# A change to a kernel

A Trainium2 kernel in raw Bass. Each change is traced through the code before it is run; then its result is given, and at the end why.

## The inputs

From the reference program:

~~~python
kernel_name = 'mk_gnn_ffn_d2_gnn_r16_ad7b88'
~~~

The reference program's inputs, by name, type and shape:

~~~text
x: float32 [6250, 256]
src: int32 [100000]
dst: int32 [100000]
edge_weight: float32 [100000]
L0_gnn_W: float32 [256, 256]
L0_gnn_bias: float32 [256]
L0_gnn_gamma: float32 [256]
L0_gnn_beta: float32 [256]
L0_ffn_attention_mask: float32 [8, 1, 1, 256]
L0_ffn_wr: float32 [256, 1]
L0_ffn_br: float32 [1]
L0_ffn_w1: float32 [256, 1024]
L0_ffn_b1: float32 [1024]
L0_ffn_w2: float32 [1024, 256]
L0_ffn_b2: float32 [256]
L1_gnn_W1: float32 [256, 256]
L1_gnn_b1: float32 [256]
L1_gnn_W2: float32 [256, 256]
L1_gnn_b2: float32 [256]
L1_gnn_eps: float32 [1]
L1_gnn_offset: float32 [256]
L1_gnn_scale: float32 [256]
L1_ffn_Wr: float32 [256, 8]
L1_ffn_br: float32 [8]
L1_ffn_ln_g: float32 [8, 256]
L1_ffn_ln_b: float32 [8, 256]
L1_ffn_W1: float32 [8, 256, 1024]
L1_ffn_b1: float32 [8, 1024]
L1_ffn_W2: float32 [8, 1024, 256]
L1_ffn_b2: float32 [8, 256]
~~~

## The kernel

This version passes the check below. Parts that the changes do not touch are left out, as marked.

~~~python
from contextlib import ExitStack, contextmanager
import concourse.bass as bass
from concourse import mybir
ALU = mybir.AluOpType
ACT = mybir.ActivationFunctionType
AX = mybir.AxisListType
F32 = mybir.dt.float32
I32 = mybir.dt.int32
U32 = mybir.dt.uint32
F32R = mybir.dt.float32r
BF16 = mybir.dt.bfloat16
P = 128
D = 256
KD = D // P
N = 6250
NT = -(-N // P)
NLAST = N - (NT - 1) * P
E = 100000
# ... lines 19 to 25 left out
RUN = 8
# ... lines 27 to 30 left out
CHUNKS = (E + NT * (P - 1 + RUN - 1)) // P
TRASH = P * CHUNKS
RECORDS = TRASH + RUNS_D * P * RUN
GB = 16
GSEM = 4
STEPS = CHUNKS // GB
BANK = 512
GROUP = 7
GROUPS = NT // GROUP
TOPK = max(1, int(0.5 * N)) - 1
NE = 8
# ... lines 42 to 44 left out
MTILES = (2 * NT * P + NE * (MT - 1)) // MT
SC = MTILES * MT // P
MIN_PAIRS = 2 * NT * P // (2 * MT)
# ... lines 48 to 53 stand in the diff
        self.engine, self.sem, self.base, self.n = engine, sem, 0, 0
    def __call__(self, instruction):
        self.n += 1
        instruction.then_inc(self.sem, 1)
        self.engine.wait_ge(self.sem, self.base + self.n)
    @contextmanager
    def loop(self, first, last, per):
        start = self.base + self.n
        with self.engine.Fori(first, last) as i:
            self.base, self.n = (i - first) * per + start, 0
            yield i
            assert self.n == per, self.n
        self.base, self.n = start + (last - first) * per, 0
def wait(engine, sem, value):
    if not (isinstance(value, int) and value <= 0):
        engine.wait_ge(sem, value)
def build(nc, x, src, dst, edge_weight, g0_w, g0_bias, g0_gamma, g0_beta, f0_wr, f0_br, f0_w1, f0_b1, f0_w2, f0_b2,
          g1_w1, g1_b1, g1_w2, g1_b2, g1_eps, g1_offset, g1_scale, m_wr, m_br, m_g, m_b, m_w1, m_b1, m_w2, m_b2, out):
    dram = lambda name, shape, dt=F32: nc.dram_tensor(name, shape, dt, kind="Internal").ap()
    table = [dram("table0", (NT * P, D)), dram("table1", (NT * P, D))]
# ... lines 74 to 80 stand in the diff
    ctx = ExitStack()
    with ctx:
        def sem(name):
            return ctx.enter_context(nc.semaphore(name))
        def sb(name, shape, dt=F32, at=None):
            return (at or ctx).enter_context(nc.sbuf_tensor(name, shape, dt))
        s = Steps(nc.vector, sem("vector_step"))
        dma_open = sem("indirect_dma_open")
        psum = ctx.enter_context(nc.psum_tensor("psum", [P, 8, BANK], F32))
        X = sb("X", [P, NT + 1, D])
        ident = sb("ident", [P, P])
        columns = sb("columns", [P, P])
        before = sb("before", [P, P])
        ones = sb("ones", [P, P])
# ... lines 95 to 102 stand in the diff
        tile_pairs = sb("tile_pairs", [P, 1], I32)
        node_of = sb("node_of", [P, SC], I32)
        home_of = sb("home_of", [P, SC], I32)
        share_of = sb("share_of", [P, SC])
        wgt = sb("wgt", [P, NT])
# ... lines 108 to 112 left out
        def row(of, t):
            return of[:, bass.ds(t, 1), :].rearrange("p a d -> p (a d)")
        def group_rows(of, g):
            return of[:, bass.ts(g, GROUP), :]
        def each_group(body):
            for g in range(GROUPS):
                body(g, g, g > 0)
# ... lines 120 to 126 left out
        def row_stats(dve, steps, rows):
            with steps.loop(0, GROUPS, 1) as g:
                for m in range(GROUP):
                    ins = dve.bn_stats(row(stats, g * GROUP + m), row(rows, g * GROUP + m))
                steps(ins)
            row_moments(dve, steps)
        def row_moments(dve, steps):
            mean, var = moments[:, :, 0], moments[:, :, 1]
# ... lines 135 to 140 left out
        var_ready, root_ready = sem("var_ready"), sem("root_ready")
        def row_rstd(dve, steps, eps, n):
            dve.tensor_scalar(rstd[:], moments[:, :, 1], eps, None, ALU.add).then_inc(var_ready, 1)
            dve.wait_ge(root_ready, n)
            steps(dve.reciprocal(rstd[:], rstd[:]))
        def row_root(act, n):
            act.wait_ge(var_ready, n)
            act.activation(rstd[:], rstd[:], ACT.Sqrt).then_inc(root_ready, 1)
# ... lines 149 to 152 left out
        with ExitStack() as scope, nc.Block() as block:
# ... lines 154 to 213 left out
            permuted, across_kept, turned, rec_kept = (sem(w) for w in ("permuted", "across_kept", "records_turned", "rec_kept"))
            scattered = [sem("scattered0"), sem("scattered1")]
            scale_ready, xn_ready = sem("x_scale_ready"), sem("xn_ready")
            stored = [sem(f"xn_stored{u}") for u in range(4)]
# ... lines 218 to 419 left out
            def _(act):
# ... lines 421 to 423 left out
                for g in range(NG):
# ... lines 425 to 435 left out
                    for t in tiles_in(g):
                        if t >= 4:
                            act.wait_ge(stored[t % 4], 16 * (t // 4))
                        act.activation(xn[:, t % 4, :], row(X, t), ACT.Identity, bias=minus_mean[:, t:t + 1],
                                       scale=rstd[:, t:t + 1]).then_inc(xn_ready, 1)
            @block.tensor
            def _(pe):
# ... lines 443 to 478 left out
                def turn(g):
                    pe.wait_ge(across_kept, g + 1)
                    if g >= 1:
                        pe.wait_ge(rec_kept, g)
                    pe.transpose(psum[:, 4, 0:2 * SLOT_C], across[:, g % 2, :], ident[0:2 * SLOT_C, 0:2 * SLOT_C]).then_inc(turned, 1)
# ... lines 484 to 515 left out
        with ExitStack() as scope, nc.Block() as block:
# ... lines 517 to 520 left out
            turned, ends_made, weights_made, fields_out = (sem(w) for w in ("fields_turned", "ends_made", "weights_made", "fields_out"))
# ... lines 522 to 535 left out
            def _(pe):
                for b in range(7):
# ... lines 538 to 543 left out
                    if b in (3, 6):
                        ins.then_inc(turned, 1)
            @block.vector
            def _(dve):
                for h, (lo, hi) in enumerate(HALVES):
                    dve.wait_ge(turned, h + 1)
# ... lines 550 to 557 left out
            def _(act):
                for h, (lo, hi) in enumerate(HALVES):
                    act.wait_ge(turned, h + 1)
                    act.copy(weight[:, lo:hi], psum[:, 2 + h, 0:hi - lo]).then_inc(weights_made, 1)
        class FinishedTile:
            def __init__(self, here, name):
                self.rows = here("rows", [P, D])
                self.staged, self.turned = sem(name + "staged"), sem(name + "tile_turned")
            def stage(self, act, k, t):
                wait(act, self.turned, k)
                act.copy(self.rows[:], row(A, t)).then_inc(self.staged, 1)
            def turn(self, pe, k, bank_free, times):
                wait(pe, bank_free, times)
                pe.wait_ge(self.staged, k + 1)
                for i in range(KD):
                    ins = pe.transpose(psum[:, 7, i * P:(i + 1) * P], self.rows[:, i * P:(i + 1) * P], ident[:])
                ins.then_inc(self.turned, 1)
        class NodeRows:
            def __init__(self, here):
# ... lines 577 to 579 left out
                self.loaded = sem("g0_w_in")
                self.xt_out, self.across, self.made, self.made_out = (sem("g0_" + w) for w in ("xt_out", "across", "made", "made_out"))
                self.counted = sem("g0_counted")
            def load(self, sp):
                sp.dma_start(self.w[:], g0_w.rearrange("(k p) n -> p k n", p=P)).then_inc(self.loaded, 16)
            def turn(self, pe, k):
                self.tile.turn(pe, k, self.made_out, k)
            def keep_turned(self, act, k):
                act.wait_ge(self.tile.turned, k + 1)
                act.copy(self.xt[:].rearrange("p k n -> p (k n)"), psum[:, 7, 0:D]).then_inc(self.xt_out, 1)
# ... lines 590 to 604 left out
            def count_nodes(self, dve, t, nodes):
                for i in range(KD):
                    ins = dve.bn_stats(node_stats[:, i, bass.ds(t, 1), :].rearrange("p a s -> p (a s)"),
                                       psum[:, 7, D + i * P:D + i * P + nodes])
                ins.then_inc(self.counted, 1)
            def keep_result(self, act, k, t):
                act.wait_ge(self.made, k + 1)
# ... lines 612 to 621 stand in the diff
                self.xt, self.hidden = here("xt", [P, KD, P]), here("hidden", [P, KD, P])
                self.result, self.centred = here("result", [P, D]), here("centred", [P, D])
                self.stat, self.mean_var, self.root = here("stat", [P, 6]), here("mean_var", [P, 2]), here("root", [P, 1])
                self.loaded = sem("g1_params")
                self.xt_out = sem("g1_xt_out")
                self.hid, self.hid_out, self.made, self.made_out = (sem("g1_" + w) for w in ("hid", "hid_out", "made", "made_out"))
                self.var_ready, self.root_ready = sem("g1_var"), sem("g1_root")
                self.step, self.stat_open = sem("g1_tile_step"), sem("g1_stat_open")
            def load(self, sp):
                sp.dma_start(self.w1[:], g1_w1.rearrange("(k p) n -> p k n", p=P)).then_inc(self.loaded, 16)
                sp.dma_start(self.w2[:], g1_w2.rearrange("(k p) n -> p k n", p=P)).then_inc(self.loaded, 16)
                sp.dma_start(self.b1[:], g1_b1).then_inc(self.loaded, 16)
# ... lines 634 to 639 stand in the diff
                act.wait_ge(self.tile.turned, k + 1)
                act.copy(self.xt[:].rearrange("p k n -> p (k n)"), psum[:, 7, 0:D]).then_inc(self.xt_out, 1)
# ... lines 642 to 661 left out
            def root_of(self, act, k):
                act.wait_ge(self.var_ready, k + 1)
                act.activation(self.root[:], self.root[:], ACT.Sqrt).then_inc(self.root_ready, 1)
            def steps_of(self, dve, k, done):
                steps = Steps(dve, self.step)
                steps.base = k * self.PER_TILE + done
                return steps
            def centre(self, dve, k):
                done = self.steps_of(dve, k, 0)
                dve.wait_ge(self.made_out, k + 1)
                done(dve.bn_stats(self.stat[:], self.result[:]))
                dve.sem_inc(self.stat_open, 1)
                done(dve.bn_aggr(self.mean_var[:], self.stat[:]))
                done(dve.scalar_tensor_tensor(self.centred[:], self.result[:], self.mean_var[:, 0:1], self.scale[:],
                                              ALU.subtract, ALU.mult))
                dve.tensor_scalar(self.root[:], self.mean_var[:, 1:2], 1e-10, None, ALU.add).then_inc(self.var_ready, 1)
            def add(self, dve, k, t):
                done = self.steps_of(dve, k, 3)
# ... lines 680 to 685 stand in the diff
                    ins = dve.tensor_tensor(group_rows(X, g), group_rows(X, g), self.offset[:].unsqueeze(1).to_broadcast([P, GROUP, D]),
                                            ALU.add)
                s(ins)
        def order_finishes(dve):
            chunk_tile_n = chunk_tile[0:1, 0:CHUNKS].rearrange("a (n g) -> a n g", g=GB)[:, :, 0]
# ... lines 691 to 695 left out
            s(dve.scalar_tensor_tensor(complete[:], finished[:, 0:STEPS], -float(NT), complete[:], ALU.add, ALU.mult))
            s(dve.tensor_scalar(finish_tile[:, 0:STEPS], complete[:], float(NT), None, ALU.add))
            last = finished[:, STEPS:STEPS + 1]
            s(dve.tensor_scalar(last, last, float(NT - 1), None, ALU.min))
            s(dve.tensor_copy(finish_tile[:, STEPS:STEPS + 1], last))
# ... lines 701 to 707 stand in the diff
                here = lambda what, shape, dt=F32: sb(name + what, shape, dt, scope)
                got = here("got", [P, 2, GB, D])
                route = here("route", [P, 2, GB, P])
                added = sem(name + "added")
# ... lines 712 to 716 left out
                def tile_to_finish(n, engine):
                    return nc.values_load(finish_tile[0:1, n:n + 1], engines=(engine,), min_val=0, max_val=NT,
                                          skip_runtime_bounds_check_because="the order is clamped to the tiles")
                def left_over(engine, body):
                    first_left = engine.value_load(finish_tile[0:1, STEPS:STEPS + 1], min_val=0, max_val=NT - 1)
                    ahead = engine.value_load(finish_tile[0:1, STEPS + 1:STEPS + 2], min_val=FINISHES - (NT - 1), max_val=FINISHES)
                    with engine.Fori(first_left, NT) as t:
                        body(t + ahead, t)
                    return ahead + (NT - 1)
# ... lines 726 to 731 stand in the diff
                        u = n % 2
                        for g in range(GROUPS_OF):
                            if n >= 2:
                                pool.wait_ge(pairs_summed, ((n - 2) * GB + (g + 1) * GSEM) // 2)
                            pool.sem_inc(dma_open, 1)
# ... lines 737 to 742 left out
                def _(dve):
# ... lines 744 to 749 left out
                    def add_sums(n, g):
# ... lines 751 to 756 left out
                        for j in range(GSEM):
# ... lines 758 to 761 left out
                            dve.wait_ge(added, c + 1)
                            dve.tensor_tensor(to, to, sums_of(c), ALU.add).then_inc(added, 1)
# ... lines 764 to 770 left out
                    dve.engine_nop().then_inc(added, 1)
                    for n in range(STEPS):
                        for g in range(GROUPS_OF):
                            add_sums(n, g)
                            if not through_mlp and n >= 2 and g == 0:
                                tiles_of.count(dve, n - 2, tile_to_finish(n - 1, mybir.EngineType.DVE))
# ... lines 777 to 790 stand in the diff
                        last = left_over(dve, lambda k, t: tiles_of.count(dve, k, t))
                        dve.wait_ge(tiles_of.made_out, last + 1)
                        tiles_of.count_nodes(dve, NT - 1, NLAST)
                @block.tensor
                def _(pe):
                    pe.wait_ge(tiles_of.loaded, tiles_of.LOADS * 16 if through_mlp else 16)
                    for n in range(STEPS):
                        u = n % 2
                        for g in range(GROUPS_OF):
                            pe.wait_ge(routed, n * GROUPS_OF + g + 1)
                            pe.wait_ge(gathered[u][g], (uses + n // 2 + 1) * (16 * GSEM))
                            for j in range(g * GSEM, (g + 1) * GSEM):
                                c = n * GB + j
                                if c % 2 == 0 and c >= 2 * BANKS:
                                    pe.wait_ge(added, c - 2 * BANKS + 3)
                                ins = pe.matmul(sums_of(c), route[:, u, j, :], got[:, u, j, :], start=True, stop=True)
                                if c % 2 == 1:
# ... lines 808 to 823 stand in the diff
                            tiles_of.turn(pe, k)
                            tiles_of.first_product(pe, k)
                            tiles_of.second_product(pe, k)
                        left_over(pe, products)
                @block.scalar
                def _(act):
                    if through_mlp:
                        act.wait_ge(tiles_of.loaded, tiles_of.LOADS * 16)
                    for n in range(1, STEPS):
                        act.wait_ge(added, n * GB + 1)
                        t = tile_to_finish(n, mybir.EngineType.Activation)
                        tiles_of.tile.stage(act, n - 1, t)
# ... lines 836 to 862 stand in the diff
                            tiles_of.keep_result(act, k, t)
                        tiles_of.keep_result(act, FINISHES - 1, previous)
                        left_over(act, finish)
        aggregate(table[0], "g0_", False, source, local, weight)
        field_scope.close()
        class Turn:
            def __init__(self, name, scope, groups=2):
                self.ring = sb(name + "ring", [P, groups, GROUP, D], at=scope)
                self.ready, self.turned, self.out = sem(name + "ring_ready"), sem(name + "turned"), sem(name + "turned_out")
            def normalise(self, dve, g, u):
                for m in range(GROUP):
                    ins = normalise_tile(dve, self.ring[:, u, m, :], X, g * GROUP + m)
                ins.then_inc(self.ready, 1)
            def turn(self, pe, g, u, m, again):
                if m == 0:
                    pe.wait_ge(self.ready, g + 1)
                if again:
                    pe.wait_ge(self.out, g * GROUP + (m + 1 - GROUP))
                for k in range(KD):
                    ins = pe.transpose(psum[:, m, k * P:(k + 1) * P], self.ring[:, u, m, k * P:(k + 1) * P], ident[:])
                ins.then_inc(self.turned, 1)
        class TokenWeights:
            def __init__(self, scope):
# ... lines 886 to 892 left out
                self.loaded, self.high, self.low = sem("f0_weights"), sem("f0_weights_hi"), sem("f0_weights_lo")
            def load(self, sp):
                sp.dma_start(self.ht[:].rearrange("p (k n) -> p k n", k=KD), f0_w1.rearrange("(k p) n -> p k n", p=P)).then_inc(self.loaded, 16)
                sp.dma_start(self.w2[:].rearrange("p (k n) -> p k n", k=HB), f0_w2.rearrange("(k p) n -> p k n", p=P)).then_inc(self.loaded, 16)
                sp.dma_start(self.b1[:], f0_b1).then_inc(self.loaded, 16)
                sp.dma_start(self.b2[:], f0_b2.rearrange("(a n) -> a n", a=1)).then_inc(self.loaded, 16)
            def split_high(self, act):
                act.wait_ge(self.loaded, 64)
                act.copy(self.w1_hi[:], self.ht[:]).then_inc(self.high, 1)
                act.copy(self.w2_hi[:], self.w2[:]).then_inc(self.high, 1)
                act.copy(self.b2_hi[:], self.b2[:]).then_inc(self.high, 1)
                act.copy(self.ones_r[:], ones[0:1, :]).then_inc(self.high, 1)
            def split_low(self, pool):
                pool.wait_ge(self.high, 4)
                pool.tensor_tensor(self.w1_lo[:], self.ht[:], self.w1_hi[:], ALU.subtract).then_inc(self.low, 1)
                pool.tensor_tensor(self.w2_lo[:], self.w2[:], self.w2_hi[:], ALU.subtract).then_inc(self.low, 1)
                pool.tensor_tensor(self.b2_lo[:], self.b2[:], self.b2_hi[:], ALU.subtract).then_inc(self.low, 1)
# ... lines 910 to 913 left out
        with ExitStack() as scope, nc.Block() as block:
# ... lines 915 to 919 left out
            wr = here("wr", [P, D])
            scored = here("scored", [P, GROUP, D])
            turn = Turn("ln1_", scope)
            params = sem("bn_params")
# ... lines 924 to 926 left out
            def _(sp):
                for to, of in ((gamma, g0_gamma), (beta, g0_beta), (bias, g0_bias)):
                    sp.dma_start(to[:], of).then_inc(params, 16)
                sp.dma_start(wr[:], f0_wr.partition_broadcast(P)).then_inc(params, 16)
                sp.dma_start(f0_br_row[:], f0_br.partition_broadcast(P)).then_inc(params, 16)
                token.load(sp)
                sp.wait_ge(params, 80)
            @block.scalar
            def _(act):
                act.wait_ge(var_ready, 2)
                act.activation(root[:], root[:], ACT.Sqrt).then_inc(root_ready, 1)
                token.split_high(act)
                row_root(act, 3)
                def turn_out(g, u, again):
                    for m in range(GROUP):
                        act.wait_ge(turn.turned, g * GROUP + (m + 1))
                        act.copy(AT[:, :, bass.ds((g * GROUP + m) * P, P)], psum[:, m, 0:D].rearrange("p (k n) -> p k n", k=KD)
                                 ).then_inc(turn.out, 1)
                over_groups(act, turn_out)
            @block.gpsimd
            def _(pool):
                token.split_low(pool)
                def residual(g, u, again):
                    pool.wait_ge(turn.ready, g + 1)
                    pool.tensor_tensor(group_rows(X, g), group_rows(X, g), turn.ring[:, u, :, :], ALU.add).then_inc(ring_used, 1)
                over_groups(pool, residual)
            @block.tensor
            def _(pe):
# ... lines 955 to 960 left out
                pe.wait_ge(params, 80)
                over_groups(pe, lambda g, u, again: [turn.turn(pe, g, u, m, u or again) for m in range(GROUP)])
            @block.vector
            def _(dve):
# ... lines 965 to 967 left out
                dve.wait_ge(params, 80)
                dve.tensor_scalar(root[:], node_moments[:, :, 1], 1e-5, None, ALU.add).then_inc(var_ready, 1)
                s(dve.tensor_tensor(shift[:], node_moments[:, :, 0], bias[:], ALU.add))
                s(dve.tensor_tensor(shift[:], bias[:], shift[:], ALU.subtract))
                dve.wait_ge(root_ready, 2)
# ... lines 973 to 992 left out
                def normalise(g, u, again):
                    if again:
                        dve.wait_ge(turn.turned, g * GROUP - GROUP)
                        dve.wait_ge(ring_used, g - 1)
                    turn.normalise(dve, g, u)
                    dve.wait_ge(turn.ready, g + 1)
                    dve.tensor_tensor(scored[:], turn.ring[:, u, :, :], wr[:].unsqueeze(1).to_broadcast([P, GROUP, D]),
                                      ALU.mult).then_inc(score_step, 1)
                    dve.wait_ge(score_step, 2 * g + 1)
                    dve.tensor_reduce(wgt[:, bass.ts(g, GROUP)], scored[:], AX.X, ALU.add).then_inc(score_step, 1)
                    dve.wait_ge(score_step, 2 * g + 2)
                over_groups(dve, normalise)
                s(dve.tensor_scalar(wgt[:], wgt[:], f0_br_row[:, 0:1], None, ALU.add))
        class TopK:
            STEPS = 36
# ... lines 1008 to 1077 left out
        with ExitStack() as scope, nc.Block() as block:
# ... lines 1079 to 1111 left out
            def _(pe):
                def work(n, searching, part):
                    if part(1):
                        m, u = part(1)
                        pe.wait_ge(x_ready, m + 1)
                        for b in range(HB):
                            wait(pe, hid_out, m * HB + (b - 3))
# ... lines 1119 to 1125 left out
                    if part(0):
                        m, u = part(0)
                        pe.wait_ge(h_split, (m + 1) * 4)
                        for j in range(2):
                            wait(pe, made_out, 2 * m + (j - 1))
# ... lines 1131 to 1139 left out
            def _(act):
                def work(n, searching, part):
                    if part(2):
                        m, u = part(2)
                        wait(act, hid, HB * (m - 1))
                        act.copy(xt_hi[:, u, :, :], AT[:, :, bass.ts(m, MT)]).then_inc(x_hi_ready, 1)
                    if part(1):
                        m, u = part(1)
                        wait(act, made, 2 * (m - 1))
                        for q in range(4):
                            wait(act, h_split, 4 * (m - 1) + (q + 1))
# ... lines 1151 to 1156 left out
                            act.copy(ht_hi[:, u, of], ht[:, of]).then_inc(h_hi, 1)
# ... lines 1158 to 1166 left out
            def _(pool):
                def work(n, searching, part):
                    if part(2):
                        m, u = part(2)
                        pool.wait_ge(x_hi_ready, m + 1)
                        pool.tensor_tensor(xt_lo[:, u, :, :], AT[:, :, bass.ts(m, MT)], xt_hi[:, u, :, :],
                                           ALU.subtract).then_inc(x_ready, 1)
                    if part(1):
                        m, u = part(1)
                        for q in range(4):
                            of = slice(q * QUARTER, (q + 1) * QUARTER)
                            pool.wait_ge(h_hi, 4 * m + (q + 1))
                            pool.tensor_tensor(ht_lo[:, u, of], ht[:, of], ht_hi[:, u, of], ALU.subtract).then_inc(h_split, 1)
# ... lines 1180 to 1197 left out
        with ExitStack() as scope, nc.Block() as block:
# ... lines 1199 to 1201 left out
            stored = sem("t1_stored")
            turn = Turn("t1_", scope, GROUPS)
            table_rows = table[1].rearrange("(t p) d -> p t d", p=P)
            @block.sync
            def _(sp):
# ... lines 1207 to 1209 left out
                def store(g, u, again):
                    sp.wait_ge(turn.ready, g + 1)
                    sp.dma_start(table_rows[:, bass.ts(g, GROUP), :], turn.ring[:, u, :, :]).then_inc(stored, 16)
                each_group(store)
                sp.wait_ge(stored, 16 * GROUPS)
# ... lines 1215 to 1217 left out
            def _(act):
                row_root(act, 4)
                act.wait_ge(eps_ready, 1)
                def keep_own(g, u, again):
                    act.wait_ge(turn.ready, g + 1)
# ... lines 1223 to 1225 left out
            def _(dve):
# ... lines 1227 to 1229 left out
                each_group(lambda g, u, again: turn.normalise(dve, g, u))
        aggregate(table[1], "g1_", True, source, local, weight)
        field_scope.close()
        graph.close()
# ... lines 1234 to 1242 stand in the diff
            pick = here("pick", [P, NT])
            expo, total = here("expo", [P, NT, NE]), here("total", [P, NT])
            prob = here("prob", [P, NT, 2])
            sums = here("sums", [P, NE, C + 1])
# ... lines 1247 to 1256 left out
            node, node2 = here("node", [P, NT]), here("node2", [P, C])
            is_lo = here("is_lo", [P, 2, 2 * GROUP, P])
# ... lines 1259 to 1267 stand in the diff
            map_ready, map_out, map_in = sem("r_map_ready"), sem("r_map_out"), sem("r_map_in")
            is_hi_ready, hots_ready, fields_ready = sem("r_is_hi_ready"), sem("r_hots_ready"), sem("r_fields_ready")
# ... lines 1270 to 1287 stand in the diff
                sp.wait_ge(map_out, 16)
                sp.dma_start(expert[:], expert_row.rearrange("(a p) -> a p", a=1)).then_inc(map_in, 16)
# ... lines 1290 to 1305 stand in the diff
                act.activation(prob[:].rearrange("p t e -> p (t e)"), top[:].rearrange("p t e -> p (t e)"),
                               ACT.Exp).then_inc(exp_done, 1)
                def fill_fields(g, u, again):
# ... lines 1309 to 1311 left out
                    for c in range(2 * GROUP):
                        at_c = g * (2 * GROUP) + c
                        ins = act.activation(fields[:, u, c, 1, :], is_hi[:, u, c, :], ACT.Copy, scale=share[:, at_c:at_c + 1])
                    ins.then_inc(fields_ready, 1)
                for g in range(GROUPS):
# ... lines 1317 to 1335 stand in the diff
                    part_of = flat[:, h * NT * NE:(h + 1) * NT * NE]
                    pe.matmul(psum[:, 3 + h, 0:NT * NE], before[:], part_of, start=True, stop=True).then_inc(ranked, 1)
                    pe.matmul(psum[:, 5 + h, 0:NT * NE], ones[:], part_of, start=True, stop=True).then_inc(ranked, 1)
                def place(g, u, again):
# ... lines 1340 to 1345 left out
                pe.matmul(psum[:, 0, 0:2 * SC], zero_row[:, 0:P], zero_row[:], start=True, stop=False)
                over_groups(pe, place)
# ... lines 1348 to 1362 stand in the diff
                s(dve.memset(zero_row[:], 0.0))
                s(dve.tensor_scalar(node[:], columns[:, 0:NT], float(P), part[:, 0:1], ALU.mult, ALU.add))
                s(dve.tensor_scalar(node2[:].rearrange("p (t k) -> p t k", k=2), node[:].unsqueeze(2).to_broadcast([P, NT, 2]),
# ... lines 1366 to 1377 stand in the diff
                    s(dve.scalar_tensor_tensor(work2[:], work2[:], -float(NE), numbers, ALU.mult, ALU.add))
                    s(dve.tensor_reduce(pick[:], work2[:], AX.X, ALU.min))
                    s(dve.tensor_scalar(pick[:], pick[:], float(NE), None, ALU.add))
                    s(dve.tensor_tensor(hot[:, :, k, :], numbers, wide(pick[:]), ALU.is_equal))
# ... lines 1382 to 1387 left out
                dve.tensor_tensor(top[:], top[:], pick[:].unsqueeze(2).to_broadcast([P, NT, 2]), ALU.subtract).then_inc(exp_ask, 1)
# ... lines 1389 to 1435 left out
                dve.tensor_scalar(exp_i[:], exp_f[:], float(NE - 1), None, ALU.min).then_inc(map_ready, 1)
# ... lines 1437 to 1439 left out
                dve.wait_ge(placed, GROUPS + 1)
# ... lines 1441 to 1446 left out
        with ExitStack() as scope, nc.Block() as block:
            here = lambda what, shape, dt=F32: sb("e_" + what, shape, dt, scope)
            def loaded_and_low(what, shape):
                loaded = here(what, shape)
# ... lines 1451 to 1466 left out
            params = sem("e_params")
# ... lines 1468 to 1470 left out
            turned, x_ready = sem("e_turned"), sem("e_x_ready")
# ... lines 1472 to 1474 left out
            added = [sem("e_added0"), sem("e_added1")]
# ... lines 1476 to 1498 left out
            def _(sp):
                def work(part):
                    if part(3):
                        m, u = part(3)
                        one = expert_of(sp, m)
                        wait(sp, hid, HB * (m - 1))
# ... lines 1505 to 1699 left out
~~~

## The check

Each version is built for the chip and then run in the instruction-level simulator with its race detector on. The run must end, and the outputs must be finite and agree with the reference within bounds. A version can fail by a data race, a semaphore race, a deadlock, NaN or inf, wrong values, a read of memory that it has not written, or a refusal by the build. The simulator fills memory that was never written with NaN and refuses most reads of bytes that still belong to an earlier tile.

## Change 1, to the kernel above

~~~diff
--- before.py
+++ after.py
@@ -48,6 +48,7 @@
 PEELED = 4
 assert MIN_PAIRS > PEELED and (MTILES - 2 * MIN_PAIRS) * MT % (2 * P) == 0
 assert EP * EJ == E and NG * GC == EJ and RUNS_D * RUN * P < BIG and CHUNKS % GB == 0 and NT % GROUP == 0 and GROUPS % 2 == 1
+LN_EPS = 1e-5
 assert RUN == 8 and P == 128 and RUNS_D <= 4 and NG <= P and NG % EG == 0 and NT <= TP == 2 * TB and NBLK <= 7 and BLK <= P
 class Steps:
     def __init__(self, engine, sem):
@@ -74,7 +75,7 @@
     records = dram("records", (2 * RECORDS,))
     kept_fields = [dram("edge_source", (P, CHUNKS), I32), dram("edge_local", (P, CHUNKS)), dram("edge_weights", (P, CHUNKS))]
     chunk_tile_row = dram("chunk_tile_row", (7 * P,), I32)
-    expert_table = dram("expert_table", (NT * P, D))
+    expert_table = dram("expert_table", ((NT + 1) * P, D))
     combined = dram("combined", ((NT + 2) * P, D))
     expert_row = dram("expert_row", (P,), I32)
     by_node = lambda a: a[0:(NT - 1) * P, :].rearrange("(t p) d -> p t d", p=P)
@@ -95,8 +96,10 @@
         ones_last = sb("ones_last", [P, P])
         part = sb("part", [P, 1])
         chunk_tile = sb("chunk_tile", [1, 7 * P], I32)
-        stats = sb("stats", [P, NT, 6])
-        moments = sb("moments", [P, NT, 2])
+        row_numbers = sb("row_numbers", [P, (NT + 1) * NE])
+        stats = row_numbers[:, 0:NT * 6].rearrange("p (t s) -> p t s", s=6)
+        moments = row_numbers[:, NT * 6:NT * 8].rearrange("p (t s) -> p t s", s=2)
+        scores = row_numbers[:].rearrange("p (t e) -> p t e", e=NE)
         rstd = sb("rstd", [P, NT])
         mw = sb("mw", [P, NT])
         expert = sb("expert", [1, P], I32)
@@ -612,10 +615,19 @@
                 act.sem_inc(dma_open, 1)
                 act.copy(row(A, t), psum[:, 7, 0:D]).then_inc(self.made_out, 1)
         class GraphTiles:
-            LOADS = 6
-            PER_TILE = 5
+            LOADS = 7
+            PER_TILE = 8
+            BANK_OF = 6
             def __init__(self, here):
                 self.tile = FinishedTile(here, "g1_")
+                self.wr = here("wr", [P, KD, NE])
+                self.normal, self.normal_t = here("normal", [P, D]), here("normal_t", [P, D])
+                self.ln_stat, self.ln_moments = here("ln_stat", [P, 6]), here("ln_moments", [P, 2])
+                self.ln_root, self.ln_inverse, self.ln_scale = here("ln_root", [P, 2]), here("ln_inverse", [P, 2]), here("ln_scale", [P, 1])
+                self.ln_var, self.ln_root_ready = sem("g1_ln_var"), sem("g1_ln_root")
+                self.normal_ready, self.landed, self.stored = sem("g1_normal"), sem("g1_normal_landed"), sem("g1_normal_stored")
+                self.normal_turned, self.normal_out = sem("g1_normal_turned"), sem("g1_normal_out")
+                self.scored, self.scores_kept = sem("g1_scored"), sem("g1_scores_kept")
                 self.w1, self.w2 = here("w1", [P, KD, D]), here("w2", [P, KD, D])
                 self.b1, self.b2 = here("b1", [P, KD]), here("b2", [1, D])
                 self.offset, self.scale = here("offset", [P, D]), here("scale", [P, D])
@@ -634,6 +646,7 @@
                 sp.dma_start(self.b2[:], g1_b2.rearrange("(a n) -> a n", a=1)).then_inc(self.loaded, 16)
                 sp.dma_start(self.offset[:], g1_offset.partition_broadcast(P)).then_inc(self.loaded, 16)
                 sp.dma_start(self.scale[:], g1_scale.partition_broadcast(P)).then_inc(self.loaded, 16)
+                sp.dma_start(self.wr[:], m_wr.rearrange("(k p) n -> p k n", p=P)).then_inc(self.loaded, 16)
             def turn(self, pe, k):
                 self.tile.turn(pe, k, self.made_out, k)
             def keep_turned(self, act, k):
@@ -680,6 +693,55 @@
                 dve.wait_ge(self.root_ready, k + 1)
                 done(dve.reciprocal(self.root[:], self.root[:]))
                 done(dve.scalar_tensor_tensor(row(X, t), self.centred[:], self.root[:, 0:1], row(X, t), ALU.mult, ALU.add))
+            def take_stats(self, dve, k, t):
+                done = self.steps_of(dve, k, 5)
+                done(dve.bn_stats(self.ln_stat[:], row(X, t)))
+                dve.sem_inc(self.stat_open, 1)
+                done(dve.bn_aggr(self.ln_moments[:], self.ln_stat[:]))
+                var = self.ln_moments[:, 1:2]
+                dve.tensor_scalar(self.ln_root[:, 0:1], var, 1.0 + LN_EPS, LN_EPS * LN_EPS, ALU.mult, ALU.add)
+                dve.tensor_scalar(self.ln_root[:, 1:2], var, LN_EPS, None, ALU.add).then_inc(self.ln_var, 1)
+            def ln_root_of(self, act, k):
+                act.wait_ge(self.ln_var, k + 1)
+                act.activation(self.ln_root[:], self.ln_root[:], ACT.Sqrt).then_inc(self.ln_root_ready, 1)
+            def normalise(self, dve, k, t):
+                done = self.steps_of(dve, k, 7)
+                dve.wait_ge(self.ln_root_ready, k + 1)
+                done(dve.reciprocal(self.ln_inverse[:], self.ln_root[:]))
+                wait(dve, self.scores_kept, k)
+                dve.tensor_tensor(self.ln_scale[:], self.ln_root[:, 0:1], self.ln_inverse[:, 1:2], ALU.mult)
+                wait(dve, self.stored, k)
+                wait(dve, self.normal_turned, k)
+                dve.tensor_scalar(self.normal[:], row(X, t), self.ln_moments[:, 0:1], self.ln_inverse[:, 0:1],
+                                  ALU.subtract, ALU.mult).then_inc(self.normal_ready, 1)
+            def store_normal(self, sp, k, t):
+                sp.wait_ge(self.normal_ready, k + 1)
+                sp.dma_start(expert_table.rearrange("(t p) d -> p t d", p=P)[:, bass.ds(t, 1), :],
+                             self.normal[:].rearrange("p (a d) -> p a d", a=1)).then_inc(self.landed, 16)
+                sp.wait_ge(self.landed, 16 * k + 16)
+                sp.sem_inc(self.stored, 1)
+            def turn_normal(self, pe, k):
+                pe.wait_ge(self.normal_ready, k + 1)
+                wait(pe, self.normal_out, k)
+                for i in range(KD):
+                    ins = pe.transpose(psum[:, self.BANK_OF, i * P:(i + 1) * P], self.normal[:, i * P:(i + 1) * P], ident[:])
+                ins.then_inc(self.normal_turned, 1)
+            def keep_normal_turned(self, act, k):
+                act.wait_ge(self.normal_turned, k + 1)
+                wait(act, self.scored, k)
+                act.copy(self.normal_t[:], psum[:, self.BANK_OF, 0:D]).then_inc(self.normal_out, 1)
+            def score(self, pe, k):
+                pe.wait_ge(self.normal_out, k + 1)
+                wait(pe, self.scores_kept, k)
+                for i in range(KD):
+                    ins = pe.matmul(psum[:, self.BANK_OF, D:D + NE], self.normal_t[:, i * P:(i + 1) * P], self.wr[:, i, :],
+                                    start=i == 0, stop=i == KD - 1)
+                ins.then_inc(self.scored, 1)
+            def keep_scores(self, act, k, t):
+                act.wait_ge(self.scored, k + 1)
+                act.sem_inc(dma_open, 1)
+                act.activation(row(scores, t), psum[:, self.BANK_OF, D:D + NE], ACT.Copy,
+                               scale=self.ln_scale[:, 0:1]).then_inc(self.scores_kept, 1)
             def add_offset(self, dve):
                 dve.wait_ge(self.loaded, self.LOADS * 16)
                 for g in range(GROUPS):
@@ -701,7 +763,7 @@
             s(dve.tensor_scalar(finish_tile[:, STEPS + 1:STEPS + 2], last, -1.0, float(STEPS - 1), ALU.mult, ALU.add))
         gathered = [[sem(f"gathered{u}{g}") for g in range(GB // GSEM)] for u in range(2)]
         def aggregate(rows, name, through_mlp, source, local, weight):
-            BANKS = 7
+            BANKS = 6 if through_mlp else 7
             GROUPS_OF = GB // GSEM
             FINISHES = STEPS - 1
             with ExitStack() as scope, nc.Block() as block:
@@ -726,6 +788,10 @@
                 @block.sync
                 def _(sp):
                     tiles_of.load(sp)
+                    if through_mlp:
+                        for k in range(FINISHES):
+                            tiles_of.store_normal(sp, k, tile_to_finish(k + 1, mybir.EngineType.SP))
+                        left_over(sp, lambda k, t: tiles_of.store_normal(sp, k, t))
                 @block.gpsimd
                 def _(pool):
                     for n in range(STEPS):
@@ -777,14 +843,26 @@
                             if through_mlp and n >= 2 and g == 1:
                                 tiles_of.centre(dve, n - 2)
                             if through_mlp and n >= 3 and g == 0:
-                                tiles_of.add(dve, n - 3, tile_to_finish(n - 2, mybir.EngineType.DVE))
+                                t = tile_to_finish(n - 2, mybir.EngineType.DVE)
+                                tiles_of.add(dve, n - 3, t)
+                                tiles_of.take_stats(dve, n - 3, t)
+                            if through_mlp and n >= 3 and g == 1:
+                                tiles_of.normalise(dve, n - 3, t)
                     if through_mlp:
-                        tiles_of.add(dve, FINISHES - 2, tile_to_finish(STEPS - 2, mybir.EngineType.DVE))
+                        t = tile_to_finish(STEPS - 2, mybir.EngineType.DVE)
+                        tiles_of.add(dve, FINISHES - 2, t)
                         tiles_of.centre(dve, FINISHES - 1)
-                        tiles_of.add(dve, FINISHES - 1, tile_to_finish(STEPS - 1, mybir.EngineType.DVE))
+                        tiles_of.take_stats(dve, FINISHES - 2, t)
+                        tiles_of.normalise(dve, FINISHES - 2, t)
+                        t = tile_to_finish(STEPS - 1, mybir.EngineType.DVE)
+                        tiles_of.add(dve, FINISHES - 1, t)
+                        tiles_of.take_stats(dve, FINISHES - 1, t)
+                        tiles_of.normalise(dve, FINISHES - 1, t)
                         def finish(k, t):
                             tiles_of.centre(dve, k)
                             tiles_of.add(dve, k, t)
+                            tiles_of.take_stats(dve, k, t)
+                            tiles_of.normalise(dve, k, t)
                         left_over(dve, finish)
                     else:
                         tiles_of.count(dve, FINISHES - 1, tile_to_finish(STEPS - 1, mybir.EngineType.DVE))
@@ -808,16 +886,26 @@
                                     ins.then_inc(pairs_summed, 1)
                             if n >= 2 and g == (0 if through_mlp else 1):
                                 tiles_of.second_product(pe, n - 2)
+                            if through_mlp and n >= 4 and g == 0:
+                                tiles_of.score(pe, n - 4)
                             if n >= 1 and g == (1 if through_mlp else 2):
                                 tiles_of.turn(pe, n - 1)
                             if n >= 1 and g == 3:
                                 tiles_of.first_product(pe, n - 1)
+                            if through_mlp and n >= 3 and g == 3:
+                                tiles_of.turn_normal(pe, n - 3)
                     tiles_of.second_product(pe, FINISHES - 1)
                     if through_mlp:
+                        tiles_of.score(pe, FINISHES - 3)
+                        for k in (FINISHES - 2, FINISHES - 1):
+                            tiles_of.turn_normal(pe, k)
+                            tiles_of.score(pe, k)
                         def products(k, t):
                             tiles_of.turn(pe, k)
                             tiles_of.first_product(pe, k)
                             tiles_of.second_product(pe, k)
+                            tiles_of.turn_normal(pe, k)
+                            tiles_of.score(pe, k)
                         left_over(pe, products)
                     else:
                         def products(k, t):
@@ -836,27 +924,42 @@
                         if through_mlp:
                             if n >= 2:
                                 tiles_of.keep_result(act, n - 2)
+                            if n >= 4:
+                                tiles_of.keep_scores(act, n - 4, tile_to_finish(n - 3, mybir.EngineType.Activation))
+                            if n >= 3:
+                                tiles_of.ln_root_of(act, n - 3)
                             tiles_of.keep_turned(act, n - 1)
                             if n >= 2:
                                 tiles_of.root_of(act, n - 2)
                             tiles_of.hide(act, n - 1)
+                            if n >= 3:
+                                tiles_of.keep_normal_turned(act, n - 3)
                         else:
                             if n >= 2:
                                 tiles_of.keep_result(act, n - 2, previous)
                             tiles_of.keep_turned(act, n - 1)
                         previous = t
-                    act.wait_ge(added, CHUNKS + 1)
                     if through_mlp:
                         tiles_of.keep_result(act, FINISHES - 1)
+                        tiles_of.keep_scores(act, FINISHES - 3, tile_to_finish(FINISHES - 2, mybir.EngineType.Activation))
                         tiles_of.root_of(act, FINISHES - 1)
+                        for k in (FINISHES - 2, FINISHES - 1):
+                            tiles_of.ln_root_of(act, k)
+                            tiles_of.keep_normal_turned(act, k)
+                            tiles_of.keep_scores(act, k, tile_to_finish(k + 1, mybir.EngineType.Activation))
+                        act.wait_ge(added, CHUNKS + 1)
                         def finish(k, t):
                             tiles_of.tile.stage(act, k, t)
                             tiles_of.keep_turned(act, k)
                             tiles_of.hide(act, k)
                             tiles_of.keep_result(act, k)
                             tiles_of.root_of(act, k)
+                            tiles_of.ln_root_of(act, k)
+                            tiles_of.keep_normal_turned(act, k)
+                            tiles_of.keep_scores(act, k, t)
                         left_over(act, finish)
                     else:
+                        act.wait_ge(added, CHUNKS + 1)
                         def finish(k, t):
                             tiles_of.tile.stage(act, k, t)
                             tiles_of.keep_turned(act, k)
@@ -1234,9 +1337,7 @@
         with ExitStack() as scope, nc.Block() as block:
             here = lambda what, shape, dt=F32: sb("r_" + what, shape, dt, scope)
             C = 2 * NT
-            wr, br = here("wr", [P, KD, NE]), here("br", [P, NE])
-            xr = here("xr", [P, GROUP, D])
-            root2 = here("root2", [P, NT])
+            br = here("br", [P, NE])
             logit, work, work2 = here("logit", [P, NT, NE]), here("work", [P, NT, NE]), here("work2", [P, NT, NE])
             hot = here("hot", [P, NT, 2, NE])
             top = here("top", [P, NT, 2])
@@ -1259,9 +1360,7 @@
             is_hi = here("is_hi", [P, 2, 2 * GROUP, SC])
             fields = here("fields", [P, 2, 2 * GROUP, 2, SC])
             pad, past_end = here("pad", [P, SC]), here("past_end", [P, 2])
-            turn = Turn("r_", scope, GROUPS)
             params = sem("r_params")
-            scored = sem("r_scored")
             kept = sem("r_kept")
             exp_ask, exp_done = sem("r_exp_ask"), sem("r_exp_done")
             hot_ready, ranked = sem("r_hot"), sem("r_ranked")
@@ -1270,18 +1369,12 @@
             placed = sem("r_placed")
             @block.sync
             def _(sp):
-                sp.dma_start(wr[:], m_wr.rearrange("(k p) n -> p k n", p=P)).then_inc(params, 16)
                 sp.dma_start(br[:], m_br.partition_broadcast(P)).then_inc(params, 16)
-                table_rows = expert_table.rearrange("(t p) d -> p t d", p=P)
-                def keep_rows(g, u, again):
-                    sp.wait_ge(turn.ready, g + 1)
-                    sp.dma_start(table_rows[:, bass.ts(g, GROUP), :], turn.ring[:, u, :, :]).then_inc(kept, 16)
-                each_group(keep_rows)
                 homes = combined.rearrange("(t p) d -> p t d", p=P)
                 sp.dma_start(homes[:, 0:NT + 1, :], X[:]).then_inc(kept, 16)
                 sp.dma_start(homes[:, NT + 1:NT + 2, :], X[:, NT:NT + 1, :]).then_inc(kept, 16)
-                sp.wait_ge(kept, 16 * GROUPS + 32)
-                sp.wait_ge(params, 32)
+                sp.wait_ge(kept, 32)
+                sp.wait_ge(params, 16)
                 sp.wait_ge(map_ready, 1)
                 sp.dma_start(expert_row.rearrange("(p a) -> p a", a=1), exp_i[:],
                              allow_slow_non_contiguous=True).then_inc(map_out, 16)
@@ -1290,16 +1383,6 @@
                 sp.wait_ge(map_in, 16)
             @block.scalar
             def _(act):
-                row_root(act, 5)
-                act.wait_ge(var_ready, 6)
-                act.activation(root2[:], root2[:], ACT.Sqrt).then_inc(root_ready, 1)
-                def turn_out(g, u, again):
-                    for m in range(GROUP):
-                        act.wait_ge(turn.turned, g * GROUP + (m + 1))
-                        if again or u:
-                            act.wait_ge(scored, g * GROUP + (m + 1 - GROUP))
-                        act.copy(xr[:, m, :], psum[:, m, 0:D]).then_inc(turn.out, 1)
-                each_group(turn_out)
                 act.wait_ge(exp_ask, 1)
                 act.activation(expo[:].rearrange("p t e -> p (t e)"), work[:].rearrange("p t e -> p (t e)"),
                                ACT.Exp).then_inc(exp_done, 1)
@@ -1317,19 +1400,6 @@
                     fill_fields(g, g % 2, g >= 2)
             @block.tensor
             def _(pe):
-                pe.wait_ge(params, 32)
-                def score(g, m):
-                    pe.wait_ge(turn.out, g * GROUP + (m + 1))
-                    for k in range(KD):
-                        ins = pe.matmul(psum[:, 7, (g * GROUP + m) * NE:(g * GROUP + m + 1) * NE], xr[:, m, k * P:(k + 1) * P],
-                                        wr[:, k, :], start=k == 0, stop=k == KD - 1)
-                    ins.then_inc(scored, 1)
-                for g in range(-1, GROUPS):
-                    for m in range(GROUP):
-                        if g + 1 < GROUPS:
-                            turn.turn(pe, g + 1, g + 1, m, g >= 0)
-                        if g >= 0:
-                            score(g, m)
                 pe.wait_ge(hot_ready, 1)
                 flat = hot[:].rearrange("p t k e -> p (t k e)")
                 for h in range(2):
@@ -1348,15 +1418,6 @@
                 pe.matmul(psum[:, 0, 0:2 * SC], zero_row[:, 0:P], zero_row[:], start=False, stop=True).then_inc(placed, 1)
             @block.vector
             def _(dve):
-                row_stats(dve, s, X)
-                row_rstd(dve, s, 1e-5, 5)
-                s(dve.tensor_tensor(root2[:], moments[:, :, 1], rstd[:], ALU.mult))
-                s(dve.tensor_tensor(root2[:], root2[:], rstd[:], ALU.mult))
-                dve.tensor_scalar(root2[:], root2[:], 1e-5, None, ALU.add).then_inc(var_ready, 1)
-                dve.wait_ge(root_ready, 6)
-                s(dve.reciprocal(pick[:], root2[:]))
-                s(dve.tensor_tensor(rstd[:], rstd[:], pick[:], ALU.mult))
-                each_group(lambda g, u, again: turn.normalise(dve, g, u))
                 s(dve.memset(keep[:], 1.0))
                 s(dve.memset(keep[:, :, 0:1], 0.0))
                 s(dve.memset(sums[:, :, 0:1], 0.0))
@@ -1366,12 +1427,10 @@
                                     1.0, None, ALU.add))
                 for j in range(2):
                     s(dve.tensor_scalar(past_end[:, j:j + 1], part[:], float((NT + j) * P + 1), None, ALU.add))
-                dve.wait_ge(params, 32)
-                dve.wait_ge(scored, NT)
+                dve.wait_ge(params, 16)
                 numbers = columns[:, 0:NE].unsqueeze(1).to_broadcast([P, NT, NE])
                 wide = lambda a: a.unsqueeze(2).to_broadcast([P, NT, NE])
-                s(dve.tensor_tensor(logit[:], psum[:, 7, 0:NT * NE].rearrange("p (t e) -> p t e", e=NE), wide(root2[:]), ALU.mult))
-                s(dve.tensor_tensor(logit[:], logit[:], br[:].unsqueeze(1).to_broadcast([P, NT, NE]), ALU.add))
+                s(dve.tensor_tensor(logit[:], scores[:, 0:NT, :], br[:].unsqueeze(1).to_broadcast([P, NT, NE]), ALU.add))
                 def best(k, scores):
                     s(dve.tensor_reduce(top[:, :, k], scores[:], AX.X, ALU.max))
                     s(dve.tensor_tensor(work2[:], scores[:], wide(top[:, :, k]), ALU.is_equal))
~~~

### Trace

1. The hunks in order.
- `LN_EPS` is a new constant.
- `expert_table` grows to (NT+1)·P = 6400 rows.
- `stats`, `moments` and a new `scores` become views of one `row_numbers` [128, 400].
- `GraphTiles`: `LOADS` 7, `PER_TILE` 8, `BANK_OF` 6, small SBUF tiles (`wr`, `normal`, `normal_t`, `ln_*`) and nine semaphores.
- `load`: a seventh DMA, for `wr`.
- New methods `take_stats`, `ln_root_of`, `normalise`, `store_normal`, `turn_normal`, `keep_normal_turned`, `score`, `keep_scores`.
- `BANKS` becomes 6 with the MLP, freeing bank 6.
- The SP, DVE, PE and ACT streams of `aggregate` gain calls to these.
- The router block loses its own row statistics, normalisation, transposes and scoring, and reads `scores`.

2. Views. NT = 49, so `stats` takes columns 0..293, `moments` 294..391, and `scores` all 400 as [128, 50, 8]. They overlap. `scores` is written only inside the second `aggregate`, after the `table1` block that uses `moments`; the removed `row_stats(dve, s, X)` was the later user printed. Block ends separate these uses. The overlap is harmless on the printed lines.

3. Trash tile. `tile_to_finish` may give t = NT = 49. `X` has 50 rows, `scores` 50, and `expert_table` now 50 tiles. The enlarged `expert_table` covers the top index.

4. Arithmetic. `ln_root` becomes sqrt(v(1+e)+e²) and sqrt(v+e); `ln_inverse[:,0:1]` is the reciprocal of the first. The removed code formed 1/sqrt(v+e) and divided it by sqrt(v/(v+e)+e), which is the same value. `ln_scale` = sqrt(v(1+e)+e²)/sqrt(v+e), equal to the old `root2`. The formulas agree.

5. Bank 6. Can the transpose for tile k+1 meet ACT's read of tile k's scores? `turn_normal(k+1)` waits `normal_ready` ≥ k+2, and that instruction sits behind `wait(dve, self.scores_kept, k)` with k replaced by k+1, so tile k's scores have been read. `score(k)` waits `normal_out` ≥ k+1, which follows ACT's copy of the turned tile. PE and ACT alternate there.

6. `normal` and its readers. `normalise(k)` waits `stored` ≥ k and `normal_turned` ≥ k before overwriting. SP increments `stored` only after `landed` reaches 16k+16, one DMA at a time. DMA and PE readers are both covered. `ln_scale` is rewritten only after `scores_kept` ≥ k.

7. Operands. `normal` takes two fp32 [P,1] scalars; PSUM is read by ACT and written by PE; `scale=self.ln_scale[:, 0:1]` is a per-partition pointer. These placements fit the Trainium skill's engine access table. SBUF growth here is a little over 2 KiB, and the whole total cannot be formed from the printed lines.

8. The step semaphore. `steps_of` sets `steps.base = k * self.PER_TILE + done`, and each `done(...)` runs `instruction.then_inc(self.sem, 1)` then `self.engine.wait_ge(self.sem, self.base + self.n)`. All tiles share `self.step`. Increments per tile: `centre` 3 (bn_stats, bn_aggr, scalar_tensor_tensor), `add` 2, `take_stats` 2, `normalise` 1. The total is 8, which equals `PER_TILE`. The offsets 0, 3, 5, 7 are right only if everything for tile k−1 has issued before `centre(k)`. Does the DVE stream keep that order?

9. DVE, by hand.
- n = 2, g = 1: `centre(0)` has base 0 and waits 1, 2, 3. The count is 3.
- n = 3, g = 0: `centre` is skipped. `add(0)` has base 3 and waits 4, 5. `take_stats(0)` has base 5 and waits 6, 7. The count is 7.
- n = 3, g = 1: the first condition in program order is `if through_mlp and n >= 2 and g == 1:`, giving `centre(1)`. Only after it comes `if through_mlp and n >= 3 and g == 1:` with `normalise(0)`.
- `centre(1)` has base 1·8+0 = 8. Its bn_stats raises the count from 7 to 8, then DVE waits for `step` ≥ 9.

10. Who could supply the ninth increment? `normalise(0)`'s reciprocal is behind the blocked wait on the same in-order DVE queue. `stat_open` is a different semaphore, and `ln_root_of` increments `ln_root_ready`. No printed line of another engine increments `g1_tile_step`, and DVE's own later increments are behind the same wait. In the old code `add(n-3)` at g = 0 completed tile k−1's 5 increments before `centre(n-2)` at g = 1, so 5·k matched exactly; moving one increment after `centre` leaves the count one short. Lines 642 to 661 are not shown and hold no visible user of it. So DVE stops at n = 3, g = 1.

11. Is `centre(1)` reached? Before the bn_stats it waits `made_out` ≥ 2, which depends on PE and ACT for tile 1. Those waits at n = 3 concern older stages: the first `score` comes at n = 4. ACT at n = 3 calls `ln_root_of(0)`, which needs `ln_var` ≥ 1, given by `take_stats(0)` at g = 0. If an earlier wait failed instead, the result would also be a stall.

12. Consequences: DVE no longer adds sums, so PE blocks on `added`, ACT on `added`, SP on `normal_ready`. All of this precedes any output.

13. Epilogue, briefly: `add(FINISHES - 2)`, then `centre(FINISHES - 1)`, before `take_stats` and `normalise` of FINISHES − 2. With exact counts `centre` would be three increments short there, so the same fault stands a second time. The `left_over` loop has the right order.

14. Weighing: bank 6, the shared views and the formulas hold on the printed lines. The step count fails on every schedule, because the order is DVE program order. The forecast is a deadlock in the second aggregation, with DVE waiting for `g1_tile_step` ≥ 9 at a count of 8.

Verdict before the run: it deadlocks (chance of passing: 4 in 100).

### Result

The version deadlocked.

~~~text
DeadlockException: Deadlock detected!
simulate(): machine quiescent with 13 timeline(s) still parked — deadlock:
  Core 0: DVE waits for an instruction of its own.
  The program has branches, so an instruction said to be still to come may never run.
  Core 0: DVE is stuck at I-28354 (EventSemaphore, just before kernel.py:687): g1_tile_step (Sem214) is 8 and must be >= 9. DVE I-28355 (BNStatsAggregate, kernel.py:687) would add 1, but comes 1 instruction after this wait, on the same engine; 407 more instructions would add to it.
  Core 0: SP is stuck at I-49554 (FusedRegOps, just before kernel.py:719): g1_normal (Sem199) is 0 and must be >= 1. DVE I-28364 (TensorScalarPtr, kernel.py:715) would add 1, but comes 6 instructions after I-28354, where DVE is stuck; 51 more instructions would add to it.
  Core 0: PE is stuck at I-39600 (Matmult, k
~~~

## Trying a fix

Steps 9, 10 and 13 found this. DVE's line shows `g1_tile_step` at 8, needing 9: seven increments of tile 0 plus the first of `centre(1)`. SP's `g1_normal` at 0 follows. `normalise` must precede the next tile's `centre`, in the epilogue too, where ACT must match.

~~~diff
--- before.py
+++ after.py
@@ -841,6 +841,4 @@
                             if not through_mlp and n >= 2 and g == 0:
                                 tiles_of.count(dve, n - 2, tile_to_finish(n - 1, mybir.EngineType.DVE))
-                            if through_mlp and n >= 2 and g == 1:
-                                tiles_of.centre(dve, n - 2)
                             if through_mlp and n >= 3 and g == 0:
                                 t = tile_to_finish(n - 2, mybir.EngineType.DVE)
@@ -849,10 +847,12 @@
                             if through_mlp and n >= 3 and g == 1:
                                 tiles_of.normalise(dve, n - 3, t)
+                            if through_mlp and n >= 2 and g == 1:
+                                tiles_of.centre(dve, n - 2)
                     if through_mlp:
                         t = tile_to_finish(STEPS - 2, mybir.EngineType.DVE)
                         tiles_of.add(dve, FINISHES - 2, t)
-                        tiles_of.centre(dve, FINISHES - 1)
                         tiles_of.take_stats(dve, FINISHES - 2, t)
                         tiles_of.normalise(dve, FINISHES - 2, t)
+                        tiles_of.centre(dve, FINISHES - 1)
                         t = tile_to_finish(STEPS - 1, mybir.EngineType.DVE)
                         tiles_of.add(dve, FINISHES - 1, t)
@@ -943,7 +943,8 @@
                         tiles_of.keep_result(act, FINISHES - 1)
                         tiles_of.keep_scores(act, FINISHES - 3, tile_to_finish(FINISHES - 2, mybir.EngineType.Activation))
-                        tiles_of.root_of(act, FINISHES - 1)
                         for k in (FINISHES - 2, FINISHES - 1):
                             tiles_of.ln_root_of(act, k)
+                            if k == FINISHES - 2:
+                                tiles_of.root_of(act, FINISHES - 1)
                             tiles_of.keep_normal_turned(act, k)
                             tiles_of.keep_scores(act, k, tile_to_finish(k + 1, mybir.EngineType.Activation))
~~~

Every tile now raises `g1_tile_step` by all 8 before the next `centre`, so its bases are exact. In the loop ACT already runs `ln_root_of(n - 3)` before `root_of(n - 2)`. The epilogue needed that order too, or DVE and ACT would wait on each other. No tile or increment is added. The remaining risk is a data race or wrong values that the early stop hid, likely small. Chance of passing: 85 in 100.

The patched version passed the check.

The pass confirms the step count and the new order in the loop and epilogue together, in the simulator only, not on a chip; no hunk of the patch was tested alone. The patch cures the fault. The cause's "must precede" holds only while both methods count on `self.step` with these bases; bases renumbered to the program order, or a separate counter, would also do. `centre` now stands behind `normalise`'s waits on ACT, PE and SP. The check found no other place to mend.

## Why change 1 failed

The deciding rule comes from the code: a base of `k * self.PER_TILE + done` is right only if every increment of tile k−1 issues before `centre(k)`. The old loop kept this by running `add` before the next `centre`. The Trainium skill says VectorE's queue is strict FIFO and that unsatisfiable semaphore waits hang a kernel, so a chip would hang too (not run).

The trace in hindsight. Steps 8 to 10 decided it and hold. Step 12's SP stall on `normal_ready` is confirmed, but its claim that PE and ACT block on `added` is false. `centre(1)` got past `made_out` ≥ 2, so ACT was already past its `added` wait of n = 3; it can go no further than `root_of(1)`, whose `var_ready` ≥ 2 comes only at the end of `centre(1)`. PE's `added` waits at n = 3 ask for at most 62 − 12 + 3 = 53, and DVE had added the sums of two groups of that step by then; PE can go no further than `turn_normal(0)` at g = 3, which waits for `normal_ready` ≥ 1. Step 13's second site was never reached in the failing run; the patched version puts `take_stats` and `normalise` of FINISHES − 2 ahead of that `centre`, and moves ACT's `root_of(FINISHES - 1)` behind `ln_root_of(FINISHES - 2)` to match. Steps 2 to 6 on the views, the trash tile, the formulas, bank 6 and `normal` are borne out by the patched version's pass in the simulator. Steps 7 and 10 touch lines left out: the space total, and lines 642 to 661.

To carry over. When a software-pipelined stream gains steps counted on an existing per-tile semaphore with base k times the per-tile count, list the increments in the engine's program order and check that all of tile k−1's come before tile k's first wait. If they do not, change the order, renumber the bases to the program order, or give the new steps their own counter. If the order is changed, check that the engines it waits on run their side in the same order, epilogue included.
